# A change to a kernel

A Trainium2 kernel in raw Bass. Each change is traced through the code before it is run; then its result is given, and at the end why.

## The inputs

The reference program's inputs, by name, type and shape:

~~~text
x: float32 [384, 1024]
src: int32 [6528]
dst: int32 [6528]
edge_type_5: int32 [6528]
L0_gnn_edge_type_weights: float32 [4]
L0_gnn_wq: float32 [1024, 1024]
L0_gnn_bq: float32 [1024]
L0_gnn_wk: float32 [1024, 1024]
L0_gnn_bk: float32 [1024]
L0_gnn_wv: float32 [1024, 1024]
L0_gnn_bv: float32 [1024]
L0_gnn_wiq: float32 [1024, 1024]
L0_gnn_biq: float32 [1024]
L0_gnn_wik: float32 [1024, 1024]
L0_gnn_bik: float32 [1024]
L0_gnn_wiv: float32 [1024, 1024]
L0_gnn_biv: float32 [1024]
L0_gnn_wo: float32 [1024, 1024]
L0_gnn_bo: float32 [1024]
L0_ffn_clip_x: float32 [1]
L0_ffn_clip_down: float32 [1]
L0_ffn_w_gate: float32 [352, 1024]
L0_ffn_w_up: float32 [352, 1024]
L0_ffn_w_down: float32 [1024, 352]
~~~

## The kernel

This version passes the check below. Parts that the changes do not touch are left out, as marked.

~~~python
from contextlib import ExitStack
import concourse.bass as bass
from concourse import mybir
F32 = mybir.dt.float32
F32R = mybir.dt.float32r
BF16 = mybir.dt.bfloat16
F16 = mybir.dt.float16
I32 = mybir.dt.int32
ALU = mybir.AluOpType
ACT = mybir.ActivationFunctionType
X_AXIS = mybir.AxisListType.X
AXES = (X_AXIS, mybir.AxisListType.XY)
P = 128
N = 384
NT = N // P
C = 1024
KT = C // P
PAIRS = 8
D = 64
HC = C // 2
E = 6528
EPS = 7
EC = 8 * EPS
ONE_HOT = (7, 6)
I_F = 352
I_TILES = [(0, P), (P, P), (2 * P, I_F - 2 * P)]
IT = len(I_TILES)
RING = 4
STAGE = 2
CV, CIV, CQ, CK, CPAIR, CO = 0, 8, 16, 24, 32, 48
CHUNKS = 56
AHEAD = 2
MAGIC = 1.5 * 2.0 ** 23
NO_EDGE = -1e30
QMAX = 127.0
LN_EPS = 1e-5
SCALE = 1.0 / D ** 0.5
BIAS_V, BIAS_Q, BIAS_K, BIAS_IQ, BIAS_IK, BIAS_IV = (KT * i for i in range(6))
CODE_LOW = -108
def gnn_ffn(nc, x, weights, biases, bias_o, edge_cols, edge_rows, edge_w, clips,
            w_gate_up, w_down, key_rows, down_scale_row, out):
    with ExitStack() as ctx:
        def sb(name, shape, dt):
            return ctx.enter_context(nc.sbuf_tensor(name, shape, dt))
        def sem(name):
            return ctx.enter_context(nc.semaphore(name))
        X = sb("X", [P, NT, C], F32)
        XT = [sb(f"XT{i}", [P, KT, N], F32R) for i in range(2)]
        AT = [sb(f"AT{i}", [P, KT, N], F32R) for i in range(2)]
        QT = [sb(f"QT{i}", [P, KT, N], F32R) for i in range(2)]
        V2 = sb("V2", [P, NT, C], F32)
        stage = sb("stage", [P, STAGE, C], F32)
        ring = [sb(f"ring{i}", [P, RING, C], F32R) for i in range(2)]
        scratch = sb("scratch", [P, 3 * NT * N], F32)
        PT = [[sb(f"PT{h}{i}", [P, NT, N], F32R) for i in range(2)] for h in range(2)]
        QP = [[sb(f"QP{h}{i}", [P, N], F32R) for i in range(2)] for h in range(2)]
        KP = [sb(f"KP{i}", [P, N], F32R) for i in range(2)]
        VP = [sb(f"VP{i}", [P, NT, P], F32R) for i in range(2)]
        guT = sb("guT", [P, KT, 2 * I_F], BF16)
        wdT = sb("wdT", [P, IT, C], BF16)
        ident = sb("ident", [P, P], F32)
# ... lines 62 to 79 left out
        wsc = sb("wsc", [P, 4, 2 * IT], F32)
        kinds = sb("kinds", [P, 4], F32)
        dsc = sb("dsc", [P, 4, KT], F32)
        ds_row = key_row[0:KT, :]
        gmx = sb("gmx", [P, 13], F32)
        nmean = sb("nmean", [P, NT], F32)
        PS = ctx.enter_context(nc.psum_tensor("PS", [P, 8, HC], F32))
        PROJ, TPOSE, SCORE, OUT = 0, 2, 4, 6
        ACC = 4
        key_bc = scratch[:, 0:2 * EPS * P].rearrange("p (b e j) -> p b e j", b=2, e=EPS)
        same = scratch[:, 2 * EPS * P:2 * EPS * P + EPS * P // 2].bitcast(BF16).rearrange("p (e j) -> p e j", e=EPS)
        onehot = scratch[:, 0:EPS * N].bitcast(BF16).rearrange("p (e s n) -> p e s n", e=EPS, s=2)
        gu_in = [V2[:, 0:2, HC:C], scratch[:, 0:C].rearrange("p (b c) -> p b c", b=2)]
        dn_in = [V2[:, 2, HC:HC + I_F], scratch[:, C:C + I_F]]
        at = 2 * EPS * P + EPS * P // 2
        gu_q = scratch[:, at:at + C // 2].bitcast(BF16).rearrange("p (b c) -> p b c", b=2)
        dn_q = scratch[:, at + C // 2:at + C // 2 + I_F // 2].bitcast(BF16)
        SM = [scratch[:, h * NT * N:(h + 1) * NT * N].rearrange("p (t n) -> p t n", t=NT) for h in range(2)]
# ... lines 98 to 107 left out
        iota_i = scratch[:, 3 * C:3 * C + N].bitcast(I32)
        gu_ps = PS[:, 2, :].bitcast(BF16).rearrange("p (k i) -> p k i", k=KT)
        dn_ps = PS[:, 3, :].bitcast(BF16)[:, 0:IT * P].rearrange("p (i o) -> p i o", i=IT)
        WO, GATE, UP, DOWN, RED = (4, 0, 6), (0, 1, 2), (3, 6, 7), (0, 1, 2, 3, 6, 7), ((2, 3), (4, 5))
        def wo_chunk(c):
            if c < RING:
                return [ring[i][:, c, :] for i in range(2)]
            area, at_c = (QT, (c - RING) * C) if c < 7 else (AT, 0)
            return [area[i][:, :, :].rearrange("p k n -> p (k n)")[:, at_c:at_c + C] for i in range(2)]
        def xq_ps(b):
            return PS[:, 4 + b, :].bitcast(BF16)[:, 0:2 * N].rearrange("p (k n) -> p k n", k=2)
        stage_in = [sem(f"stage_in{i}") for i in range(STAGE)]
        w_high = sem("w_high")
        w_low = sem("w_low")
# ... lines 122 to 137 left out
        proj_low = sem("proj_low")
# ... lines 139 to 150 left out
        ffn_evac = sem("ffn_evac")
# ... lines 152 to 155 left out
        exp_done = sem("exp_done")
        p_ready = sem("p_ready")
        vp_high = sem("vp_high")
        vp_low = sem("vp_low")
        o_full = sem("o_full")
        o_high = sem("o_high")
        o_low = sem("o_low")
        soft_in = sem("soft_in")
        ds_turned = sem("ds_turned")
        ds_made = sem("ds_made")
# ... lines 166 to 170 left out
        wo_full = sem("wo_full")
# ... lines 172 to 189 left out
            def __init__(self, eng, s):
                self.eng, self.sem, self.n = eng, s, 0
            def link(self, ins):
                ins.then_inc(self.sem, 1)
                self.n = self.n + 1
            def join(self):
                self.eng.wait_ge(self.sem, self.n)
            def step(self, ins):
                self.link(ins)
                self.join()
        block = ctx.enter_context(nc.Block())
        @block.sync
        def _(sp):
            def load(c, slot):
                sp.dma_start(stage[:, slot, :], weights[bass.ds(c, 1), :, :].rearrange("c p n -> p (c n)")
                             ).then_inc(stage_in[slot], 16)
            def load_ffn(i, j):
                slot = j % 2
                sp.wait_ge(ffn_q, 4 * i + (j + 1))
                if j < IT:
                    sp.dma_start(gu_in[slot], w_gate_up[bass.ds(IT * i + j, 1), :, :].rearrange(
                        "s p (b n) -> p (s b) n", b=2)
                                 ).then_inc(ffn_in[slot], 16)
                sp.dma_start(dn_in[slot], w_down[bass.ds(4 * i + j, 1), :, :].rearrange("s p n -> p (s n)")
                             ).then_inc(ffn_in[slot], 16)
            for t in (0, 2):
                sp.dma_start(X[:, t, :], x[t * P:(t + 1) * P, :]).then_inc(x_in[t], 16)
            for c in range(STAGE):
                load(c, c)
            def chunks(first, last):
                with sp.Fori(first // 2, last // 2) as i:
                    for j in range(2):
                        sp.wait_ge(w_low, 2 * i + (j - 1))
                        load(2 * i + j, j)
            chunks(2, 4)
            sp.wait_ge(t_full, KT)
            load_ffn(0, 0)
            sp.wait_ge(keys_made, 1)
            sp.dma_start(key_rows, key_row[:, :]).then_inc(keys_out, 16)
            sp.wait_ge(keys_out, 16)
            with sp.Fori(0, 4) as i:
                for j in range(2):
                    sp.wait_ge(key_used, 2 * i + (j + 1))
                    sp.dma_start(key_bc[:, j, :, :],
                                 key_rows[bass.ds((2 * i + j) * EPS, EPS), :].unsqueeze(0).to_broadcast([P, EPS, P])
                                 ).then_inc(key_in[j], 16)
                    sp.wait_ge(w_low, 2 * i + (j + 3))
                    load(2 * i + (j + 4), j)
            sp.wait_ge(key_used, 8 + 2)
            load_ffn(0, 1)
            with sp.Fori(0, 1) as i:
                for j in range(4):
                    sp.wait_ge(w_low, 4 * i + (j + 11))
                    load(4 * i + (j + 12), j % STAGE)
                    load_ffn(i + (j + 2) // 4, (j + 2) % 4)
            for j in range(4):
                sp.wait_ge(w_low, j + 15)
                load(j + 16, j % STAGE)
                if j < 2:
                    load_ffn(1, j + 2)
            chunks(20, 38)
            sp.wait_ge(ds_made, 1)
            sp.dma_start(down_scale_row.rearrange("(s p) -> s p", p=P), ds_row[:, :]).then_inc(dsc_out, 16)
            chunks(38, CHUNKS)
            sp.wait_ge(dsc_out, 16)
            sp.wait_ge(w_low, CHUNKS - 1)
            sp.dma_start(ds_bc, down_scale_row.rearrange("(a n) -> a n", a=1).to_broadcast([P, C])
                         ).then_inc(dsbc_in, 16)
# ... lines 258 to 264 left out
        def _(pool):
# ... lines 266 to 282 left out
            def low(c, slot):
                pool.wait_ge(w_high, c + 1)
                pool.tensor_tensor(ring[1][:, slot, :], stage[:, slot % STAGE, :],
                                   ring[0][:, slot, :].bitcast(F32), ALU.subtract).then_inc(w_low, 1)
# ... lines 287 to 298 left out
            for c in range(CPAIR, CPAIR + 6):
                low(c, c % RING)
            def spare_low(c):
                pool.wait_ge(w_high, c + 1)
                high, low_part = wo_chunk(c - CO)
                pool.tensor_tensor(low_part, stage[:, c % STAGE, :], high.bitcast(F32), ALU.subtract).then_inc(w_low, 1)
            def pair_v(u):
                pool.wait_ge(vp_high, u + 1)
                pool.tensor_tensor(VP[1][:, :, :], V2[:, :, bass.ds(u * P, P)],
                                   VP[0][:, :, :].bitcast(F32), ALU.subtract).then_inc(vp_low, 1)
            with pool.Fori(0, 3) as i:
                for b in range(2):
                    pair_v(2 * i + b)
                    low(4 * i + (38 + 2 * b), (2 + 2 * b) % RING)
                    low(4 * i + (39 + 2 * b), (3 + 2 * b) % RING)
            pair_v(6)
            low(50, 2)
            low(51, 3)
            spare_low(52)
            pair_v(7)
            for c in range(53, CHUNKS):
                spare_low(c)
            for t in range(0, 2 * NT, 2):
                pool.wait_ge(d_scaled, t + 1)
                pool.tensor_tensor(X[:, t // 2, 0:HC], X[:, t // 2, 0:HC], V2[:, t // 2, 0:HC], ALU.add
                                   ).then_inc(y_out[0], 1)
        @block.scalar
        def _(act):
# ... lines 327 to 338 left out
            def high(c2, c, slot):
                act.wait_ge(stage_in[slot % STAGE], 16 * (c2 + 1))
                act.wait_ge(w_used, c + 1)
                act.activation(ring[0][:, slot, :], stage[:, slot % STAGE, :], ACT.Copy).then_inc(w_high, 1)
            def spare_high(c):
                act.wait_ge(stage_in[c % STAGE], 16 * (c // 2 + 1))
                act.wait_ge(w_used, RING + (CO if c == CHUNKS - 1 else CO - 1))
                act.activation(wo_chunk(c - CO)[0], stage[:, c % STAGE, :], ACT.Copy).then_inc(w_high, 1)
            def t_take(tau, bank, dst):
                act.wait_ge(t_full, tau + 1)
                act.activation(dst, PS[:, bank, 0:N], ACT.Copy).then_inc(t_high, 1)
# ... lines 350 to 356 left out
            def early(dst, chunk0, bias0):
                with act.Fori(0, 2) as i:
                    for j in range(4):
                        high(2 * i + ((chunk0 + AHEAD + j) // 2), 4 * i + (chunk0 + AHEAD + j), (j + AHEAD) % RING)
                        act.wait_ge(w_used, 4 * i + (RING + chunk0 + j + 1))
                        act.activation(dst[0][:, bass.ds(4 * i + j, 1), :].rearrange("p k n -> p (k n)"),
                                       PS[:, PROJ + j % 2, 0:N], ACT.Identity,
                                       bias=bias[:, bass.ds(4 * i + (bias0 + j), 1)]).then_inc(proj_high, 1)
# ... lines 365 to 388 left out
            def q_high(t):
                act.wait_ge(w_used, 2 * t + (RING + CPAIR + 1))
                for h in range(2):
                    r = slice(h * D, h * D + D)
                    ins = act.activation(QP[h][0][r, :], PS[r, PROJ, 0:N], ACT.Identity,
                                         bias=bias[r, bass.ds(t + BIAS_IQ, 1)])
                ins.then_inc(proj_high, 1)
            def k_high(t):
                act.wait_ge(w_used, 2 * t + (RING + CPAIR + 2))
                act.activation(KP[0][:, :], PS[:, PROJ + 1, 0:N], ACT.Identity,
                               bias=bias[:, bass.ds(t + BIAS_IK, 1)]).then_inc(proj_high, 1)
            def v_high(u):
                act.wait_ge(o_full, 2 * u + 1)
                act.activation(VP[0][:, :, :], V2[:, :, bass.ds(u * P, P)],
                               ACT.Copy).then_inc(vp_high, 1)
            def exps(p, h):
                act.wait_ge(nb_ready, 2 * p + (h + 1))
                for m in range(NT):
                    ins = act.activation(SM[h][:, m, :], SM[h][:, m, :], ACT.Exp, scale=SCALE,
                                         bias=smx[:, 1, h * NT + m:h * NT + m + 1],
                                         accum_out=smx[:, 2, h * NT + m:h * NT + m + 1])
                ins.then_inc(exp_done, 1)
            def o_take(u, h):
                r = slice(h * D, h * D + D)
                act.wait_ge(o_full, 2 * u + (h + 2))
                act.activation(XT[0][r, bass.ds(u, 1), :].rearrange("p k n -> p (k n)"), PS[r, OUT + h, 0:N],
                               ACT.Identity, bias=bias[r, bass.ds(u + BIAS_IV, 1)]).then_inc(o_high, 1)
            def probs_high(u):
                for h in range(2):
                    for m in range(NT):
                        t_take(6 * u + (8 + 3 * h + m), TPOSE + (h * NT + m) % 2, PT[h][0][:, m, :])
            high(17, 34, 2)
            q_high(0)
            high(17, 35, 3)
# ... lines 423 to 425 left out
            exps(0, 1)
            high(18, 36, 0)
            high(18, 37, 1)
            k_high(1)
            def pair(u, split, project, score=True):
                v_high(u)
                probs_high(u)
                if split:
                    high(*split[0])
                o_take(u, 0)
                if score:
                    exps(u + 1, 0)
                if project:
                    q_high(u + 2)
                if score:
                    exps(u + 1, 1)
                o_take(u, 1)
                if split:
                    high(*split[1])
                if project:
                    k_high(u + 2)
            with act.Fori(0, 3) as i:
                for b in range(2):
                    pair(2 * i + b, [(2 * i + (19 + b), 4 * i + (38 + 2 * b), (2 + 2 * b) % RING),
                                     (2 * i + (19 + b), 4 * i + (39 + 2 * b), (3 + 2 * b) % RING)], True)
            pair(6, [(25, 50, 2), (25, 51, 3)], False)
            spare_high(52)
            v_high(7)
            probs_high(7)
            o_take(7, 0)
            spare_high(53)
            o_take(7, 1)
            spare_high(54)
            spare_high(55)
            chain.step(act.activation(rs[:, 4, :], kinds[:, 0:NT], ACT.Sqrt))
            for m in range(NT):
                act.wait_ge(var_ready, NT + m + 1)
                act.activation(rs[:, 1, m:m + 1], rs[:, 0, m:m + 1], ACT.Sqrt).then_inc(root_ready, 1)
                act.activation(V2[:, m, :], X[:, m, :], ACT.Identity, bias=nmean[:, m:m + 1]).then_inc(centred, 1)
            chain.step(act.activation(rs[:, 4, :], kinds[:, 0:NT], ACT.Exp))
            act.wait_ge(centred, NT)
# ... lines 467 to 486 left out
        def _(pe):
# ... lines 488 to 497 left out
            def passes(outs, lhs, rhs, start, stop):
                for n, (a, b) in enumerate(((0, 0), (0, 1), (1, 0))):
                    ins = pe.matmul(outs, lhs[a], rhs[b], start=start and n == 0, stop=stop and n == 2,
                                    skip_group_check=True)
                return ins
            def begin(c, a):
                pe.wait_ge(w_low, c + 1)
                if a is not None:
                    pe.wait_ge(proj_low, a + 1)
            def part(slot, bank, src, ks, after=None, turned=False):
                w = [ring[i][:, slot, :].rearrange("p (k o) -> p k o", k=KT) for i in range(2)]
                for k in ks:
                    if turned:
                        pe.wait_ge(t_low, k + 3)
                    ins = passes(PS[:, PROJ + bank, 0:N], [w[i][:, k, :] for i in range(2)],
                                 [src[i][:, k, :] for i in range(2)], k == 0, k == KT - 1)
                    if after and k < KT - 1:
                        after(k)
                return ins
            def finish(ins):
                ins.then_inc(w_used, 1)
            def project(c, a, slot, src):
                begin(c, a)
                finish(part(slot, slot % 2, src, range(KT)))
# ... lines 522 to 526 left out
            def ffn_turn(i, j):
                pe.wait_ge(ffn_q, 4 * i + (j + 3))
                pe.wait_ge(ffn_evac, 4 * i + (j + 1))
                if j < IT:
                    iw = I_TILES[j][1]
                    for k in range(KT):
                        pe.transpose(gu_ps[:, k, 0:iw], gu_q[0:iw, k // 4, k % 4 * P:(k % 4 + 1) * P], wide[0:iw, 2 * P:2 * P + iw])
                for t, (i0, iw) in enumerate(I_TILES):
                    ins = pe.transpose(dn_ps[0:iw, t, :], dn_q[:, i0:i0 + iw], wide[:, 2 * P:3 * P])
                ins.then_inc(ffn_full, 1)
# ... lines 537 to 547 left out
                                         [w[s][:, k2, :] for s in range(2)], k == 0, k == KT - 1)
                    ins.then_inc(w_used, 1)
                    ffn_turn(i, j)
            pe.wait_ge(ffn_evac, 8 + 1)
            pe.transpose(PS[0:KT, TPOSE, 0:P], dsc[:, 1, :], ident[:, :]).then_inc(ds_turned, 1)
            pe.wait_ge(acc_free, 3 * NT)
            pe.wait_ge(diag_ready, 1)
            for s in range(NT):
                pe.matmul(PS[:, ACC + s, 0:N], diag[:, :], wide[:, (2 - s) * P:(5 - s) * P], start=True, stop=False,
                          skip_group_check=True)
            def edge(e, slot):
                pe.wait_ge(oh_ready, e + 1)
                for s in range(NT):
                    ins = pe.matmul(PS[:, ACC + s, 0:N], onehot[:, slot, 0, s * P:(s + 1) * P],
                                    onehot[:, slot, 1, :], start=False, stop=False, skip_group_check=True)
                ins.then_inc(oh_used, 1)
# ... lines 564 to 572 left out
            with pe.Fori(0, 2) as i:
                for j in range(4):
                    project(4 * i + (CK + j), 4 * i + (16 + j), j, XT)
            pe.wait_ge(proj_low, 24 + 2)
            def score(p, m):
                for h in range(2):
                    pe.wait_ge(s_free, 6 * p + (2 * m + h + 1))
                    passes(PS[:, SCORE + h, 0:N], [QP[h][s][:, m * P:(m + 1) * P] for s in range(2)],
                           [KP[s][:, :] for s in range(2)], True, True).then_inc(s_full, 1)
            def turn_probs(u, h, m):
                if m == 0:
                    pe.wait_ge(p_ready, 2 * u + (h + 1))
                pe.wait_ge(t_low, 6 * u + (8 + 3 * h + m + 1))
                for n in range(NT):
                    ins = pe.transpose(PS[:, TPOSE + (h * NT + m) % 2, n * P:(n + 1) * P],
                                       SM[h][:, n, m * P:(m + 1) * P], ident[:, :])
                ins.then_inc(t_full, 1)
            def weigh(u, h):
                pe.wait_ge(vp_low, u + 1)
                pe.wait_ge(t_low, 6 * u + (8 + 3 * h + 3 + 2))
                pe.wait_ge(o_low, 2 * u + (h + 1))
                for m in range(NT):
                    ins = passes(PS[:, OUT + h, 0:N], [VP[s][:, m, :] for s in range(2)],
                                 [PT[h][s][:, m, :] for s in range(2)], m == 0, m == NT - 1)
                ins.then_inc(o_full, 1)
            project(32, 24, 0, QT)
            project(33, 25, 1, AT)
            pe.wait_ge(proj_low, 26 + 2)
            begin(34, 26)
            score(0, 0)
            part(2, 0, QT, range(0, 4))
            score(0, 1)
            finish(part(2, 0, QT, range(4, 8)))
            score(0, 2)
            project(35, 27, 3, AT)
            def pair(u, c0, slot0, scores=True, proj=True):
                a0 = 2 * u + 28
                turn_probs(u, 0, 0)
                turn_probs(u, 0, 1)
                if proj:
                    begin(c0, a0)
                    part(slot0, 0, QT, range(0, 3))
                turn_probs(u, 0, 2)
                turn_probs(u, 1, 0)
                if proj:
                    part(slot0, 0, QT, range(3, 6))
                turn_probs(u, 1, 1)
                turn_probs(u, 1, 2)
                if proj:
                    finish(part(slot0, 0, QT, range(6, 8)))
                if scores:
                    pe.wait_ge(proj_low, a0 + 2)
                    score(u + 1, 0)
                weigh(u, 0)
                if scores:
                    score(u + 1, 1)
                if proj:
                    begin(c0 + 1, a0 + 1)
                    part(slot0 + 1, 1, AT, range(0, 3))
                if scores:
                    score(u + 1, 2)
                if proj:
                    part(slot0 + 1, 1, AT, range(3, 6))
                weigh(u, 1)
                if proj:
                    finish(part(slot0 + 1, 1, AT, range(6, 8)))
            with pe.Fori(0, 3) as i:
                for b in range(2):
                    pair(2 * i + b, 4 * i + (36 + 2 * b), 2 * b)
            pair(6, None, None, True, False)
            pair(7, None, None, False, False)
            for m in range(NT):
                for hf in range(2):
                    for j in range(4):
                        if m == 0:
                            pe.wait_ge(w_low, CO + 4 * hf + j + 1)
                        if m == 0 and hf == 0:
                            pe.wait_ge(o_low, 4 * (j + 1) + 2)
                        w = [chunk[:, :].rearrange("p (k o) -> p k o", k=2) for chunk in wo_chunk(4 * hf + j)]
                        for k2 in range(2):
                            k = 2 * j + k2
                            ins = passes(PS[:, WO[m] + hf, :], [XT[i][:, k, m * P:(m + 1) * P] for i in range(2)],
                                         [w[i][:, k2, :] for i in range(2)], k == 0, k == KT - 1)
                    ins.then_inc(wo_full, 1)
            def reduce_max(n):
                row, all_rows = RED[n]
                for i in range(3):
                    pe.wait_ge(red_t, 3 * n + i + 1)
                    ins = pe.transpose(PS[0:1, row, i * P:(i + 1) * P], gmx[:, 4 * n + i:4 * n + i + 1], ident[:, :])
                ins.then_inc(red_b, 1)
                pe.wait_ge(red_m, n + 1)
                pe.matmul(PS[:, all_rows, 0:1], ones[:, :], gmx[0:1, 8:9], start=True, stop=True).then_inc(red_b, 1)
            reduce_max(0)
            def turn_ints(k):
                pe.wait_ge(xq_ready, k // 2 * NT + NT)
                if k >= 2:
                    pe.wait_ge(xqt_evac, k - 1)
                for k2 in range(2):
                    for m in range(NT):
                        cs = slice((k % 2 * 2 + k2) * P, (k % 2 * 2 + k2 + 1) * P)
                        ins = pe.transpose(xq_ps(k % 2)[:, k2, m * P:(m + 1) * P], xq[k // 2][:, m, cs],
                                           wide[:, 2 * P:3 * P])
                ins.then_inc(xqt_full, 1)
# ... lines 676 to 696 left out
        def _(dve):
# ... lines 698 to 706 left out
            def moments(m):
                for g in range(2):
                    chain.link(dve.bn_stats(stats[:, m, g, :], X[:, m, g * HC:(g + 1) * HC]))
                chain.join()
                chain.step(dve.bn_aggr(mv[:, m, :], stats[:, m, :, :].rearrange("p a b -> p (a b)")))
                dve.tensor_scalar(rs[:, 0, m:m + 1], mv[:, m, 1:2], LN_EPS, None, ALU.add).then_inc(var_ready, 1)
            def norm(n, m):
                v, root, inv, two = (rs[:, c, m:m + 1] for c in range(4))
                dve.wait_ge(root_ready, NT * n + m + 1)
                chain.step(dve.reciprocal(inv, root))
                chain.step(dve.scalar_tensor_tensor(two, inv, v, root, ALU.mult, ALU.add))
                chain.step(dve.tensor_scalar(two, two, 0.5, None, ALU.mult))
                chain.step(dve.reciprocal(inv, two))
                dve.tensor_scalar(V2[:, m, :], X[:, m, :], mv[:, m, 0:1], inv,
                                  ALU.subtract, ALU.mult).then_inc(y_ready, 1)
# ... lines 722 to 730 left out
            def t_rest(tau, bank, high, low):
                dve.wait_ge(t_high, tau + 1)
                dve.tensor_tensor(low, PS[:, bank, 0:N], high.bitcast(F32), ALU.subtract).then_inc(t_low, 1)
            for k in range(KT):
                t_rest(k, k, XT[0][:, k, :], XT[1][:, k, :])
            SRC, DST, KEY, TYP, NEG, VAL = range(6)
# ... lines 737 to 755 left out
            def tile_low(a, k, b, dst, col):
                dve.wait_ge(proj_high, a + 1)
                at_k = [dst[s][:, bass.ds(k, 1), :].rearrange("p k n -> p (k n)") for s in range(2)]
                dve.scalar_tensor_tensor(at_k[1], PS[:, PROJ + b, 0:N], bias[:, bass.ds(col, 1)],
                                         at_k[0].bitcast(F32), ALU.add, ALU.subtract).then_inc(proj_low, 1)
            dve.wait_ge(small_in, 3 * 16)
            def to_ints(both, turned):
                for src, _, sc, col in both:
                    chain.link(dve.tensor_reduce(sc[:, 0, col], src, AXES[len(src.shape) - 2], ALU.max, apply_absolute_value=True))
                chain.join()
                for _, _, sc, col in both:
                    chain.link(dve.tensor_scalar(sc[:, 1, col], sc[:, 0, col], 1.0 / QMAX, None, ALU.mult))
                chain.join()
                for _, _, sc, col in both:
                    chain.link(dve.reciprocal(sc[:, 2, col], sc[:, 1, col]))
                chain.join()
                for src, _, sc, col in both:
                    chain.link(dve.tensor_scalar(src, src, sc[:, 2, col], MAGIC, ALU.mult, ALU.add))
                chain.join()
                dve.wait_ge(ffn_evac, turned)
                for src, q, _, _ in both:
                    ins = dve.tensor_scalar(q, src, MAGIC, None, ALU.subtract)
                ins.then_inc(ffn_q, 1)
            def later_edge(s, b, n):
                dve.wait_ge(key_in[b], n)
                cols = bass.ds(s * EPS, EPS) if not isinstance(s, int) else slice(s * EPS, (s + 1) * EPS)
                dve.wait_ge(key_used, s + 2)
                chain.step(dve.tensor_tensor(same[:, :, :], key_bc[:, b, :, :],
                                             ecol[:, KEY, cols].unsqueeze(2).to_broadcast([P, EPS, P]),
                                             ALU.is_equal))
                chain.step(dve.tensor_tensor(same[:, :, :], same[:, :, :],
                                             tri[:, :].unsqueeze(1).to_broadcast([P, EPS, P]), ALU.mult))
                dve.tensor_reduce(dup[:, cols], same[:, :, :], X_AXIS, ALU.max).then_inc(key_used, 1)
            def ffn_step(i, j):
                dve.wait_ge(ffn_in[j % 2], [64 * i + 32, 48 * i + 32, 64 * i + 64, 48 * i + 48][j])
                gu = [(gu_in[j % 2], gu_q, wsc, bass.ds(IT * i + j, 1))] if j < IT else []
                to_ints(gu + [(dn_in[j % 2], dn_q, dsc, bass.ds(4 * i + j, 1))], 4 * i + (j + 1))
            base = chain.n
            with dve.Fori(0, 3) as i:
                for b in range(2):
# ... lines 796 to 806 left out
            chain.step(dve.tensor_tensor(ecol[:, VAL, :], ecol[:, VAL, :], dup[:, :], ALU.mult))
            for s in range(1, 8):
                ffn_step(s // 4, s % 4)
            dve.wait_ge(ds_turned, 1)
            dve.tensor_copy(ds_row[:, :], PS[0:KT, TPOSE, 0:P]).then_inc(ds_made, 1)
            dve.wait_ge(ffn_full, 8)
            def one_hot(first, before, n):
                for s in range(n):
                    e = first + s
                    dve.wait_ge(oh_used, before + (min(s, ONE_HOT[1] - 1) + 1 + EPS))
                    dve.tensor_scalar(onehot[:, s, 0, :], iota[:, :], ecol[:, SRC, bass.ds(e, 1)],
                                      ecol[:, VAL, bass.ds(e, 1)], ALU.is_equal, ALU.mult)
                    dve.tensor_scalar(onehot[:, s, 1, :], iota[:, :], ecol[:, DST, bass.ds(e, 1)],
                                      None, ALU.is_equal).then_inc(oh_ready, 1)
            def q_tile(s, b):
                tile_low(s + 8, s, b, QT, s + BIAS_Q)
            ROUND = sum(ONE_HOT)
# ... lines 824 to 849 left out
                tile_low(2 * w + 17, 2 * w + 1, 1, AT, 2 * w + (BIAS_K + 1))
                chain.step(dve.tensor_tensor(mask, mask, SM[1], ALU.add))
            chain.n = base + 8
            def q_low(t):
                dve.wait_ge(proj_high, 2 * t + 25)
                for h in range(2):
                    r = slice(h * D, h * D + D)
                    ins = dve.scalar_tensor_tensor(QP[h][1][r, :], PS[r, PROJ, 0:N], bias[r, bass.ds(t + BIAS_IQ, 1)],
                                                   QP[h][0][r, :].bitcast(F32), ALU.add, ALU.subtract)
                ins.then_inc(proj_low, 1)
            def k_low(t):
                dve.wait_ge(proj_high, 2 * t + 26)
                dve.scalar_tensor_tensor(KP[1][:, :], PS[:, PROJ + 1, 0:N], bias[:, bass.ds(t + BIAS_IK, 1)],
                                         KP[0][:, :].bitcast(F32), ALU.add, ALU.subtract).then_inc(proj_low, 1)
            def masked(p, m):
                for h in range(2):
                    dve.wait_ge(s_full, 6 * p + (2 * m + h + 1))
                    dve.sem_inc(s_seen, 1)
                    dve.tensor_tensor_reduce(SM[h][:, m, :], PS[:, SCORE + h, 0:N], mask[:, m, :], 1.0, -3e38,
                                             ALU.add, ALU.max, smx[:, 0, h * NT + m:h * NT + m + 1]
                                             ).then_inc(s_free, 1)
            def negate(p):
                dve.wait_ge(s_free, 6 * p + (6 + 2))
                for h in range(2):
                    hs = slice(h * NT, (h + 1) * NT)
                    dve.tensor_scalar(smx[:, 1, hs], smx[:, 0, hs], -SCALE, None, ALU.mult).then_inc(nb_ready, 1)
            def normalise(p, h):
                hs = slice(h * NT, (h + 1) * NT)
                dve.wait_ge(exp_done, 2 * p + (h + 1))
                chain.step(dve.reciprocal(smx[:, 3, hs], smx[:, 2, hs]))
                for m in range(NT):
                    ins = dve.tensor_scalar(SM[h][:, m, :], SM[h][:, m, :], smx[:, 3, h * NT + m:h * NT + m + 1],
                                            None, ALU.mult)
                ins.then_inc(p_ready, 1)
            def o_rest(u, h):
                r = slice(h * D, h * D + D)
                at_u = [XT[s][r, bass.ds(u, 1), :].rearrange("p k n -> p (k n)") for s in range(2)]
                dve.wait_ge(o_high, 2 * u + (h + 1))
                dve.scalar_tensor_tensor(at_u[1], PS[r, OUT + h, 0:N], bias[r, bass.ds(u + BIAS_IV, 1)],
                                         at_u[0].bitcast(F32), ALU.add, ALU.subtract).then_inc(o_low, 1)
            q_low(0)
            k_low(0)
            masked(0, 0)
            masked(0, 1)
            masked(0, 2)
            negate(0)
            q_low(1)
            normalise(0, 0)
            normalise(0, 1)
            k_low(1)
            def pair(u, scores=True, proj=True):
                for h in range(2):
                    for m in range(NT):
                        t_rest(6 * u + (8 + 3 * h + m), TPOSE + (h * NT + m) % 2, PT[h][0][:, m, :], PT[h][1][:, m, :])
                if scores:
                    masked(u + 1, 0)
                    masked(u + 1, 1)
                    masked(u + 1, 2)
                    negate(u + 1)
                o_rest(u, 0)
                if proj:
                    q_low(u + 2)
                if scores:
                    normalise(u + 1, 0)
                    normalise(u + 1, 1)
                o_rest(u, 1)
                if proj:
                    k_low(u + 2)
            base = chain.n
            with dve.Fori(0, 3) as i:
                for b in range(2):
                    chain.n = 4 * i + (base + 2 * b)
                    pair(2 * i + b)
            chain.n = base + 12
            pair(6, True, False)
            pair(7, False, False)
            def greatest(n):
                row, all_rows = RED[n]
                dve.wait_ge(red_b, 2 * n + 1)
                dve.tensor_reduce(gmx[0:1, 8:9], PS[0:1, row, 0:3 * P], X_AXIS, ALU.max).then_inc(red_m, 1)
                dve.wait_ge(red_b, 2 * n + 2)
                chain.step(dve.tensor_tensor(gmx[:, 9 + n:10 + n], PS[:, all_rows, 0:1], clip[:, 2, n:n + 1], ALU.mult))
# ... lines 932 to 968 left out
            def round_off(src, dst):
                chain.step(dve.tensor_scalar(src, src, QMAX, -QMAX - 1.0, ALU.min, ALU.max))
                return dve.tensor_scalar(dst, src, MAGIC, MAGIC, ALU.add, ALU.subtract)
# ... lines 972 to 1004 left out
NAMES = ["x", "weights", "biases", "bias_o", "edge_cols", "edge_rows", "edge_w", "clips",
# ... lines 1006 to 1010 left out
    def tiles(w):
        return np.asarray(w).reshape(KT, P, KT, P).transpose(0, 3, 2, 1).reshape(KT, P, C)
    def halves(w):
        return np.asarray(w).reshape(2, HC, 4, 2, P).transpose(0, 2, 4, 3, 1).reshape(8, P, C)
# ... lines 1015 to 1033 left out
def kernel(**inputs):
# ... lines 1035 to 1039 left out
    args = [nc.dram_tensor(f"in_{n}", arrays[f"in_{n}"].shape, mybir.dt.from_np(arrays[f"in_{n}"].dtype),
                           kind="ExternalInput").ap() for n in NAMES]
    key_rows = nc.dram_tensor("key_rows", (EC, P), F32, kind="Internal").ap()
    down_scale_row = nc.dram_tensor("down_scale_row", (C,), F32, kind="Internal").ap()
    out = nc.dram_tensor("out", (N, C), F32, kind="ExternalOutput").ap()
# ... lines 1045 to 1048 left out
~~~

## The check

Each version is built for the chip and then run in the instruction-level simulator with its race detector on. The run must end, and the outputs must be finite and agree with the reference within bounds. A version can fail by a data race, a semaphore race, a deadlock, NaN or inf, wrong values, a read of memory that it has not written, or a refusal by the build. The simulator fills memory that was never written with NaN and refuses most reads of bytes that still belong to an earlier tile.

## Change 1, to the kernel above

~~~diff
--- before.py
+++ after.py
@@ -89,8 +89,8 @@
         key_bc = scratch[:, 0:2 * EPS * P].rearrange("p (b e j) -> p b e j", b=2, e=EPS)
         same = scratch[:, 2 * EPS * P:2 * EPS * P + EPS * P // 2].bitcast(BF16).rearrange("p (e j) -> p e j", e=EPS)
         onehot = scratch[:, 0:EPS * N].bitcast(BF16).rearrange("p (e s n) -> p e s n", e=EPS, s=2)
-        gu_in = [V2[:, 0:2, HC:C], scratch[:, 0:C].rearrange("p (b c) -> p b c", b=2)]
-        dn_in = [V2[:, 2, HC:HC + I_F], scratch[:, C:C + I_F]]
+        gu_in = [V2[:, 0:2, HC:C], scratch[:, 0:C].rearrange("p (b c) -> p b c", b=2), V2[:, 0:2, 0:HC]]
+        dn_in = [V2[:, 2, HC:HC + I_F], scratch[:, C:C + I_F], V2[:, 2, 0:I_F]]
         at = 2 * EPS * P + EPS * P // 2
         gu_q = scratch[:, at:at + C // 2].bitcast(BF16).rearrange("p (b c) -> p b c", b=2)
         dn_q = scratch[:, at + C // 2:at + C // 2 + I_F // 2].bitcast(BF16)
@@ -108,7 +108,7 @@
         iota_i = scratch[:, 3 * C:3 * C + N].bitcast(I32)
         gu_ps = PS[:, 2, :].bitcast(BF16).rearrange("p (k i) -> p k i", k=KT)
         dn_ps = PS[:, 3, :].bitcast(BF16)[:, 0:IT * P].rearrange("p (i o) -> p i o", i=IT)
-        WO, GATE, UP, DOWN, RED = (4, 0, 6), (0, 1, 2), (3, 6, 7), (0, 1, 2, 3, 6, 7), ((2, 3), (4, 5))
+        WO, GATE, UP, DOWN, RED = (0, 4, 6), (0, 1, 2), (3, 6, 7), (0, 1, 2, 3, 6, 7), ((2, 3), (4, 5))
         def wo_chunk(c):
             if c < RING:
                 return [ring[i][:, c, :] for i in range(2)]
@@ -156,6 +156,7 @@
         exp_done = sem("exp_done")
         p_ready = sem("p_ready")
         vp_high = sem("vp_high")
+        vp_seen = sem("vp_seen")
         vp_low = sem("vp_low")
         o_full = sem("o_full")
         o_high = sem("o_high")
@@ -206,11 +207,12 @@
             def load_ffn(i, j):
                 slot = j % 2
                 sp.wait_ge(ffn_q, 4 * i + (j + 1))
+                buf = 2 if (i, j) == (0, 1) else slot
                 if j < IT:
-                    sp.dma_start(gu_in[slot], w_gate_up[bass.ds(IT * i + j, 1), :, :].rearrange(
+                    sp.dma_start(gu_in[buf], w_gate_up[bass.ds(IT * i + j, 1), :, :].rearrange(
                         "s p (b n) -> p (s b) n", b=2)
                                  ).then_inc(ffn_in[slot], 16)
-                sp.dma_start(dn_in[slot], w_down[bass.ds(4 * i + j, 1), :, :].rearrange("s p n -> p (s n)")
+                sp.dma_start(dn_in[buf], w_down[bass.ds(4 * i + j, 1), :, :].rearrange("s p n -> p (s n)")
                              ).then_inc(ffn_in[slot], 16)
             for t in (0, 2):
                 sp.dma_start(X[:, t, :], x[t * P:(t + 1) * P, :]).then_inc(x_in[t], 16)
@@ -224,6 +226,7 @@
             chunks(2, 4)
             sp.wait_ge(t_full, KT)
             load_ffn(0, 0)
+            load_ffn(0, 1)
             sp.wait_ge(keys_made, 1)
             sp.dma_start(key_rows, key_row[:, :]).then_inc(keys_out, 16)
             sp.wait_ge(keys_out, 16)
@@ -236,17 +239,11 @@
                     sp.wait_ge(w_low, 2 * i + (j + 3))
                     load(2 * i + (j + 4), j)
             sp.wait_ge(key_used, 8 + 2)
-            load_ffn(0, 1)
-            with sp.Fori(0, 1) as i:
-                for j in range(4):
-                    sp.wait_ge(w_low, 4 * i + (j + 11))
-                    load(4 * i + (j + 12), j % STAGE)
-                    load_ffn(i + (j + 2) // 4, (j + 2) % 4)
-            for j in range(4):
-                sp.wait_ge(w_low, j + 15)
-                load(j + 16, j % STAGE)
-                if j < 2:
-                    load_ffn(1, j + 2)
+            for s in range(2, 8):
+                sp.wait_ge(w_low, s + 9)
+                load(s + 10, s % STAGE)
+                load_ffn(s // 4, s % 4)
+            chunks(18, 20)
             chunks(20, 38)
             sp.wait_ge(ds_made, 1)
             sp.dma_start(down_scale_row.rearrange("(s p) -> s p", p=P), ds_row[:, :]).then_inc(dsc_out, 16)
@@ -303,7 +300,10 @@
                 high, low_part = wo_chunk(c - CO)
                 pool.tensor_tensor(low_part, stage[:, c % STAGE, :], high.bitcast(F32), ALU.subtract).then_inc(w_low, 1)
             def pair_v(u):
+                pool.wait_ge(o_full, 2 * u + 1)
+                pool.tensor_copy(VP[0][:, :, :], V2[:, :, bass.ds(u * P, P)]).then_inc(vp_high, 1)
                 pool.wait_ge(vp_high, u + 1)
+                pool.sem_inc(vp_seen, 1)
                 pool.tensor_tensor(VP[1][:, :, :], V2[:, :, bass.ds(u * P, P)],
                                    VP[0][:, :, :].bitcast(F32), ALU.subtract).then_inc(vp_low, 1)
             with pool.Fori(0, 3) as i:
@@ -311,12 +311,11 @@
                     pair_v(2 * i + b)
                     low(4 * i + (38 + 2 * b), (2 + 2 * b) % RING)
                     low(4 * i + (39 + 2 * b), (3 + 2 * b) % RING)
+            low(50, 2)
             pair_v(6)
-            low(50, 2)
             low(51, 3)
-            spare_low(52)
             pair_v(7)
-            for c in range(53, CHUNKS):
+            for c in range(52, CHUNKS):
                 spare_low(c)
             for t in range(0, 2 * NT, 2):
                 pool.wait_ge(d_scaled, t + 1)
@@ -397,10 +396,6 @@
                 act.wait_ge(w_used, 2 * t + (RING + CPAIR + 2))
                 act.activation(KP[0][:, :], PS[:, PROJ + 1, 0:N], ACT.Identity,
                                bias=bias[:, bass.ds(t + BIAS_IK, 1)]).then_inc(proj_high, 1)
-            def v_high(u):
-                act.wait_ge(o_full, 2 * u + 1)
-                act.activation(VP[0][:, :, :], V2[:, :, bass.ds(u * P, P)],
-                               ACT.Copy).then_inc(vp_high, 1)
             def exps(p, h):
                 act.wait_ge(nb_ready, 2 * p + (h + 1))
                 for m in range(NT):
@@ -413,10 +408,9 @@
                 act.wait_ge(o_full, 2 * u + (h + 2))
                 act.activation(XT[0][r, bass.ds(u, 1), :].rearrange("p k n -> p (k n)"), PS[r, OUT + h, 0:N],
                                ACT.Identity, bias=bias[r, bass.ds(u + BIAS_IV, 1)]).then_inc(o_high, 1)
-            def probs_high(u):
-                for h in range(2):
-                    for m in range(NT):
-                        t_take(6 * u + (8 + 3 * h + m), TPOSE + (h * NT + m) % 2, PT[h][0][:, m, :])
+            def probs_high(u, first, last):
+                for n in range(first, last):
+                    t_take(6 * u + (8 + n), TPOSE + n % 2, PT[n // NT][0][:, n % NT, :])
             high(17, 34, 2)
             q_high(0)
             high(17, 35, 3)
@@ -426,34 +420,36 @@
             exps(0, 1)
             high(18, 36, 0)
             high(18, 37, 1)
+            probs_high(0, 0, 2)
             k_high(1)
-            def pair(u, split, project, score=True):
-                v_high(u)
-                probs_high(u)
-                if split:
-                    high(*split[0])
+            def pair(u, half, c, slot, project=True):
+                probs_high(u, 2, 6)
+                high(half, c, slot)
                 o_take(u, 0)
-                if score:
-                    exps(u + 1, 0)
+                exps(u + 1, 0)
                 if project:
                     q_high(u + 2)
-                if score:
-                    exps(u + 1, 1)
+                exps(u + 1, 1)
                 o_take(u, 1)
-                if split:
-                    high(*split[1])
                 if project:
                     k_high(u + 2)
+                probs_high(u + 1, 0, 2)
+                high(half, c + 1, slot + 1)
             with act.Fori(0, 3) as i:
                 for b in range(2):
-                    pair(2 * i + b, [(2 * i + (19 + b), 4 * i + (38 + 2 * b), (2 + 2 * b) % RING),
-                                     (2 * i + (19 + b), 4 * i + (39 + 2 * b), (3 + 2 * b) % RING)], True)
-            pair(6, [(25, 50, 2), (25, 51, 3)], False)
+                    pair(2 * i + b, 2 * i + (19 + b), 4 * i + (38 + 2 * b), (2 + 2 * b) % RING)
+            high(25, 50, 2)
+            probs_high(6, 2, 6)
+            high(25, 51, 3)
+            o_take(6, 0)
+            exps(7, 0)
             spare_high(52)
-            v_high(7)
-            probs_high(7)
+            exps(7, 1)
+            o_take(6, 1)
+            probs_high(7, 0, 2)
+            spare_high(53)
+            probs_high(7, 2, 6)
             o_take(7, 0)
-            spare_high(53)
             o_take(7, 1)
             spare_high(54)
             spare_high(55)
@@ -548,8 +544,6 @@
                                          [w[s][:, k2, :] for s in range(2)], k == 0, k == KT - 1)
                     ins.then_inc(w_used, 1)
                     ffn_turn(i, j)
-            pe.wait_ge(ffn_evac, 8 + 1)
-            pe.transpose(PS[0:KT, TPOSE, 0:P], dsc[:, 1, :], ident[:, :]).then_inc(ds_turned, 1)
             pe.wait_ge(acc_free, 3 * NT)
             pe.wait_ge(diag_ready, 1)
             for s in range(NT):
@@ -573,7 +567,8 @@
             with pe.Fori(0, 2) as i:
                 for j in range(4):
                     project(4 * i + (CK + j), 4 * i + (16 + j), j, XT)
-            pe.wait_ge(proj_low, 24 + 2)
+            pe.wait_ge(ffn_evac, 8 + 1)
+            pe.transpose(PS[0:KT, TPOSE, 0:P], dsc[:, 1, :], ident[:, :]).then_inc(ds_turned, 1)
             def score(p, m):
                 for h in range(2):
                     pe.wait_ge(s_free, 6 * p + (2 * m + h + 1))
@@ -597,63 +592,83 @@
                 ins.then_inc(o_full, 1)
             project(32, 24, 0, QT)
             project(33, 25, 1, AT)
+            begin(34, 26)
+            part(2, 0, QT, range(0, 4))
             pe.wait_ge(proj_low, 26 + 2)
-            begin(34, 26)
             score(0, 0)
-            part(2, 0, QT, range(0, 4))
+            part(2, 0, QT, range(4, 6))
             score(0, 1)
-            finish(part(2, 0, QT, range(4, 8)))
+            finish(part(2, 0, QT, range(6, 8)))
             score(0, 2)
-            project(35, 27, 3, AT)
-            def pair(u, c0, slot0, scores=True, proj=True):
+            begin(35, 27)
+            part(3, 1, AT, range(0, 6))
+            turn_probs(0, 0, 0)
+            turn_probs(0, 0, 1)
+            finish(part(3, 1, AT, range(6, 8)))
+            def pair(u, c0, slot0):
                 a0 = 2 * u + 28
-                turn_probs(u, 0, 0)
-                turn_probs(u, 0, 1)
-                if proj:
-                    begin(c0, a0)
-                    part(slot0, 0, QT, range(0, 3))
+                begin(c0, a0)
+                part(slot0, 0, QT, range(0, 3))
                 turn_probs(u, 0, 2)
                 turn_probs(u, 1, 0)
-                if proj:
-                    part(slot0, 0, QT, range(3, 6))
+                part(slot0, 0, QT, range(3, 6))
                 turn_probs(u, 1, 1)
                 turn_probs(u, 1, 2)
-                if proj:
-                    finish(part(slot0, 0, QT, range(6, 8)))
-                if scores:
-                    pe.wait_ge(proj_low, a0 + 2)
-                    score(u + 1, 0)
+                finish(part(slot0, 0, QT, range(6, 8)))
+                pe.wait_ge(proj_low, a0 + 2)
+                score(u + 1, 0)
                 weigh(u, 0)
-                if scores:
-                    score(u + 1, 1)
-                if proj:
-                    begin(c0 + 1, a0 + 1)
-                    part(slot0 + 1, 1, AT, range(0, 3))
-                if scores:
-                    score(u + 1, 2)
-                if proj:
-                    part(slot0 + 1, 1, AT, range(3, 6))
+                score(u + 1, 1)
+                begin(c0 + 1, a0 + 1)
+                part(slot0 + 1, 1, AT, range(0, 2))
+                score(u + 1, 2)
+                part(slot0 + 1, 1, AT, range(2, 6))
                 weigh(u, 1)
-                if proj:
-                    finish(part(slot0 + 1, 1, AT, range(6, 8)))
+                finish(part(slot0 + 1, 1, AT, range(6, 8)))
+                turn_probs(u + 1, 0, 0)
+                turn_probs(u + 1, 0, 1)
             with pe.Fori(0, 3) as i:
                 for b in range(2):
                     pair(2 * i + b, 4 * i + (36 + 2 * b), 2 * b)
-            pair(6, None, None, True, False)
-            pair(7, None, None, False, False)
+            def output(m, hf, j):
+                w = [chunk[:, :].rearrange("p (k o) -> p k o", k=2) for chunk in wo_chunk(4 * hf + j)]
+                if m == 0:
+                    pe.wait_ge(w_low, CO + 4 * hf + j + 1)
+                    pe.wait_ge(o_low, 4 * (j + 1) + 2)
+                for k2 in range(2):
+                    k = 2 * j + k2
+                    ins = passes(PS[:, WO[m] + hf, :], [XT[i][:, k, m * P:(m + 1) * P] for i in range(2)],
+                                 [w[i][:, k2, :] for i in range(2)], k == 0, k == KT - 1)
+                if j == 3:
+                    ins.then_inc(wo_full, 1)
+            turn_probs(6, 0, 2)
+            turn_probs(6, 1, 0)
+            pe.wait_ge(proj_low, 42)
+            score(7, 0)
+            turn_probs(6, 1, 1)
+            turn_probs(6, 1, 2)
+            score(7, 1)
+            weigh(6, 0)
+            score(7, 2)
+            weigh(6, 1)
+            output(0, 0, 0)
+            output(0, 0, 1)
+            turn_probs(7, 0, 0)
+            turn_probs(7, 0, 1)
+            output(0, 0, 2)
+            turn_probs(7, 0, 2)
+            turn_probs(7, 1, 0)
+            output(0, 1, 0)
+            turn_probs(7, 1, 1)
+            turn_probs(7, 1, 2)
+            output(0, 1, 1)
+            weigh(7, 0)
+            weigh(7, 1)
+            output(0, 1, 2)
             for m in range(NT):
                 for hf in range(2):
-                    for j in range(4):
-                        if m == 0:
-                            pe.wait_ge(w_low, CO + 4 * hf + j + 1)
-                        if m == 0 and hf == 0:
-                            pe.wait_ge(o_low, 4 * (j + 1) + 2)
-                        w = [chunk[:, :].rearrange("p (k o) -> p k o", k=2) for chunk in wo_chunk(4 * hf + j)]
-                        for k2 in range(2):
-                            k = 2 * j + k2
-                            ins = passes(PS[:, WO[m] + hf, :], [XT[i][:, k, m * P:(m + 1) * P] for i in range(2)],
-                                         [w[i][:, k2, :] for i in range(2)], k == 0, k == KT - 1)
-                    ins.then_inc(wo_full, 1)
+                    for j in range(3 if m == 0 else 0, 4):
+                        output(m, hf, j)
             def reduce_max(n):
                 row, all_rows = RED[n]
                 for i in range(3):
@@ -788,8 +803,9 @@
                 dve.tensor_reduce(dup[:, cols], same[:, :, :], X_AXIS, ALU.max).then_inc(key_used, 1)
             def ffn_step(i, j):
                 dve.wait_ge(ffn_in[j % 2], [64 * i + 32, 48 * i + 32, 64 * i + 64, 48 * i + 48][j])
-                gu = [(gu_in[j % 2], gu_q, wsc, bass.ds(IT * i + j, 1))] if j < IT else []
-                to_ints(gu + [(dn_in[j % 2], dn_q, dsc, bass.ds(4 * i + j, 1))], 4 * i + (j + 1))
+                buf = 2 if (i, j) == (0, 1) else j % 2
+                gu = [(gu_in[buf], gu_q, wsc, bass.ds(IT * i + j, 1))] if j < IT else []
+                to_ints(gu + [(dn_in[buf], dn_q, dsc, bass.ds(4 * i + j, 1))], 4 * i + (j + 1))
             base = chain.n
             with dve.Fori(0, 3) as i:
                 for b in range(2):
@@ -807,8 +823,6 @@
             chain.step(dve.tensor_tensor(ecol[:, VAL, :], ecol[:, VAL, :], dup[:, :], ALU.mult))
             for s in range(1, 8):
                 ffn_step(s // 4, s % 4)
-            dve.wait_ge(ds_turned, 1)
-            dve.tensor_copy(ds_row[:, :], PS[0:KT, TPOSE, 0:P]).then_inc(ds_made, 1)
             dve.wait_ge(ffn_full, 8)
             def one_hot(first, before, n):
                 for s in range(n):
@@ -850,6 +864,8 @@
                 tile_low(2 * w + 17, 2 * w + 1, 1, AT, 2 * w + (BIAS_K + 1))
                 chain.step(dve.tensor_tensor(mask, mask, SM[1], ALU.add))
             chain.n = base + 8
+            dve.wait_ge(ds_turned, 1)
+            dve.tensor_copy(ds_row[:, :], PS[0:KT, TPOSE, 0:P]).then_inc(ds_made, 1)
             def q_low(t):
                 dve.wait_ge(proj_high, 2 * t + 25)
                 for h in range(2):
@@ -893,36 +909,39 @@
             masked(0, 1)
             masked(0, 2)
             negate(0)
+            normalise(0, 0)
             q_low(1)
-            normalise(0, 0)
             normalise(0, 1)
+            def probs_low(u, first, last):
+                for n in range(first, last):
+                    t_rest(6 * u + (8 + n), TPOSE + n % 2, PT[n // NT][0][:, n % NT, :], PT[n // NT][1][:, n % NT, :])
+            probs_low(0, 0, 2)
             k_low(1)
-            def pair(u, scores=True, proj=True):
-                for h in range(2):
-                    for m in range(NT):
-                        t_rest(6 * u + (8 + 3 * h + m), TPOSE + (h * NT + m) % 2, PT[h][0][:, m, :], PT[h][1][:, m, :])
-                if scores:
-                    masked(u + 1, 0)
-                    masked(u + 1, 1)
-                    masked(u + 1, 2)
-                    negate(u + 1)
+            def pair(u, proj=True):
+                probs_low(u, 2, 6)
+                masked(u + 1, 0)
+                masked(u + 1, 1)
+                masked(u + 1, 2)
+                negate(u + 1)
                 o_rest(u, 0)
+                normalise(u + 1, 0)
                 if proj:
                     q_low(u + 2)
-                if scores:
-                    normalise(u + 1, 0)
-                    normalise(u + 1, 1)
+                normalise(u + 1, 1)
                 o_rest(u, 1)
                 if proj:
                     k_low(u + 2)
+                probs_low(u + 1, 0, 2)
             base = chain.n
             with dve.Fori(0, 3) as i:
                 for b in range(2):
                     chain.n = 4 * i + (base + 2 * b)
                     pair(2 * i + b)
             chain.n = base + 12
-            pair(6, True, False)
-            pair(7, False, False)
+            pair(6, False)
+            probs_low(7, 2, 6)
+            o_rest(7, 0)
+            o_rest(7, 1)
             def greatest(n):
                 row, all_rows = RED[n]
                 dve.wait_ge(red_b, 2 * n + 1)
~~~

### Trace

1. Hunks in order.
 - `gu_in`/`dn_in` gain a third buffer in `V2[:, :, 0:HC]`; `WO` becomes (0, 4, 6); semaphore `vp_seen` is added.
 - sync: `load_ffn(0, 1)` moves ahead of the key DMA into buffer 2, and the loads of chunks 12 to 19 are re-rolled.
 - pool: `pair_v` now makes `VP[0]` too; `low(50)` and `spare_low(52)` move.
 - scalar: `v_high` is gone; `probs_high` is split 2 + 4; the tail is reordered.
 - tensor: the `dsc` transpose moves after the CK projections, a `proj_low` wait of 26 goes, the pair schedule is skewed, and `output` interleaves with pairs 6 and 7.
 - vector: `buf` in `ffn_step`, the `ds_row` copy moves, `probs_low` is split, `normalise` moves before `q_low`.

2. Third FFN buffer. Shapes: `V2[:, 0:2, 0:HC]` is [128, 2, 512] and `V2[:, 2, 0:I_F]` is [128, 352], equal to the others. `load_ffn(0,1)` waits `ffn_q` 2. `ffn_turn(0,0)` waits 3 after one vector step, so the base is 2 and the wait needs no step. `ffn_in[1]` gets 32, then 48, 80 and 96, which matches `[.., 48*i+32, .., 48*i+48]`. Both sides choose buffer 2 for (0,1) only.

3. Does anything else write V2's low half while it holds FFN data? The IV projection accumulates a half over j = 0..3 and can be evacuated only after j = 3. Before chunk j = 3, tensor runs `ffn_turn(0,2)`, which waits `ffn_q` 5, so steps (0,0), (0,1) and (0,2) are over. The earlier content is released by `sp.wait_ge(t_full, KT)`, already used for the high half. Aliases declared in lines 98 to 107 are left out.

4. Re-rolled loads. The rule is `w_low >= c - 1` for chunk c. s = 2: wait 11, load 12, slot 0, then ffn (0,2). s = 7: wait 16, load 17, slot 1, then (1,3). `chunks(18, 20)` waits 17 and 18. The sequence and the counts are as before. `load_ffn(0,3)` into scratch still follows `key_used` 10 and `ffn_q` 4.

5. The `dsc` transpose. It writes bank 2 after `ffn_evac` 9. The next writer of bank 2 is `turn_probs(0,0,0)`, which waits `p_ready` 1; the vector engine raises that in `normalise(0,0)`, after its `ds_row` copy, and its queue is strict FIFO. Could sync block? It waits `ds_made` only after chunk 37, and tensor needs just chunk 31 before the transpose. The removed vector wait was near the one-hot writes over `gu_q`, but `ffn_full` 8 remains and covers those transposes.

6. The removed wait `proj_low` 26. `begin` waits a + 1 with base 2. Project 32 reads QT, complete at tile 15, and waits 25. Project 33 reads AT, whose last tile 23 needs count 26, and `begin(33, 25)` waits exactly 26. `score(0,0)` waits 28, which is tile 25, k(0). Closed.

7. `pair_v` on Pool. `tensor_copy` reads SBUF V2 and writes SBUF F32R, legal for Pool. Overwriting VP needs the earlier weigh finished: `o_full` base 1, wait 2u+1; u = 0 waits 1, u = 3 waits 7 (weigh(2,1)), u = 7 waits 15 (weigh(6,1)). The subtract waits `vp_high` u+1 on the copy's own completion, which covers the Trainium skill's warning that Pool instructions are no barrier between Q7 cores.

8. For u = 0 that `o_full` wait is met by the base, so who orders the V2 evacuation before Pool's read? Pool first runs `low(37)`, waiting `w_high` 38. Scalar's `high(37)` waits `w_used` 38, and tensor passed `acc_free` before the edges and those projections. V2 writes from either engine are therefore ordered.

9. Steady loop, u = 2. Tensor enters with turns n = 0, 1 already issued, and `begin(40, 32)` needs `proj_low` 33, tile 30 = q(3). Turn n = 2 needs `t_low` 23 = base 2 + 20 + 1, so n = 0 has been taken. `score(3,0)` waits 34, k(3). `masked(3,0)` overwrites SM only after `probs_low(2,2,6)`, hence after all six turns. `q_high(4)` stays behind `exps(3,0)`, which needs every score of pair 3. `k_high(4)` waits for chunk 41, finished after `score(3,2)`.

10. PT reuse: `probs_high(3,0,2)` follows `o_take(2,0)` and `o_take(2,1)`, so both weighs have read PT. Could the skew deadlock? Scalar's `high(43)` waits behind turn (3,0,1), and tensor reaches that turn after chunk 41, whose high and low parts belong to scalar and pool pair 1. Chunk 42's high comes after `probs_high(2,2,6)`. No cycle. In the prologue, `k_high(1)` follows the two takes, and tensor finishes chunk 35 after the same two turns.

11. Vector chain: `normalise` gives two steps per pair; `4*i + (base + 2*b)` and `base + 12` still hold.

12. Tail. `proj_low` 42 = 2 + 40 tiles, so PROJ banks 0 and 1 have been read before `output(0,0,0)` writes bank 0. `score(7,1)` waits for `masked(7,0)`, which needs turns up to (6,1,2), issued before it. `output(0,0,2)` needs `o_low` 14, pairs 0 to 5. `output(0,1,0)` needs `w_low` 53: `spare_low(52)` stands after `pair_v(7)`, which waits for weigh(6,1), issued earlier. `output(0,1,1)` needs chunk 53; its high precedes `probs_high(7,2,6)` and needs `low(51)` for its stage slot, which stands before `pair_v(7)`. `output(0,1,2)` needs chunk 54, high after `o_take(7,1)`; weigh(7,1) is issued before. No cycle.

13. Bank use: m = 0 takes banks 0 and 1, the turns 2 and 3, weigh 6 and 7; each output group starts once in its own bank. m = 1 writes banks 4 and 5 after `o_low` 18, past every masked read in vector order; m = 2 writes 6 and 7 after both `o_take` and `o_rest`. `wo_full` is raised only at j = 3, order unchanged. The readers of `WO[m]` stand in left-out lines. Spare chunks enter QT after `w_used` for chunk 46 and AT after 47, as their waits state.

14. Forecast: no fault found. The riskiest new access is Pool's read of V2 and write of `VP[0]`, closed by `pool.wait_ge(o_full, 2 * u + 1)` and the `w_high` chain; after it the V2 low-half buffer, closed by the `ffn_q` wait in `ffn_turn`. What remains is hidden aliases. A pass is expected.

Verdict before the run: it passes the check (chance of passing: 80 in 100).

### Result

The version passed the check.

## Why change 1 passed

A near version deadlocked:

~~~text
DeadlockException: Deadlock detected!
simulate(): machine quiescent with 19 timeline(s) still parked — deadlock:
  Core 0: DVE waits for PE, PE waits for DVE.
  The program has branches, so an instruction said to be still to come may never run.
  Core 0: DVE is stuck at I-3291 (TensorCopy, kernel.py:827): ds_turned (Sem151) is 0 and must be >= 1. PE I-2061 (Matmult, kernel.py:571) would add 1, but comes 315 instructions after I-1662, where PE is stuck.
  Core 0: PE is stuck at I-1662 (Matmult, kernel.py:555): oh_ready (Sem129) is 0 and mu
~~~

From that version to this one:

~~~diff
--- before.py
+++ after.py
@@ -824,6 +824,4 @@
             for s in range(1, 8):
                 ffn_step(s // 4, s % 4)
-            dve.wait_ge(ds_turned, 1)
-            dve.tensor_copy(ds_row[:, :], PS[0:KT, TPOSE, 0:P]).then_inc(ds_made, 1)
             dve.wait_ge(ffn_full, 8)
             def one_hot(first, before, n):
@@ -867,4 +865,6 @@
                 chain.step(dve.tensor_tensor(mask, mask, SM[1], ALU.add))
             chain.n = base + 8
+            dve.wait_ge(ds_turned, 1)
+            dve.tensor_copy(ds_row[:, :], PS[0:KT, TPOSE, 0:P]).then_inc(ds_made, 1)
             def q_low(t):
                 dve.wait_ge(proj_high, 2 * t + 25)
~~~

The place most easily broken is the pair of moves for `ds_turned`. This change issues the tensor engine's `dsc` transpose after the edge matmuls and the CK projections. The vector engine's wait had to move past the one-hot work as well.

In the near version the wait still stood before `one_hot`. The message shows the cycle. DVE sits at `TensorCopy` with `ds_turned` 0. The transpose that would add 1 comes 315 instructions after the matmul where PE is stuck. PE is stuck with `oh_ready` 0, and `edge` waits `oh_ready` at `e + 1`. Only `one_hot` is printed raising `oh_ready`, and it stood behind DVE's wait.

The deciding rule comes from the code and the message: an engine's program halts at an unmet wait, so the increments its peer needs must stand before that wait.

Hunk 1 removes the wait and the copy from before `dve.wait_ge(ffn_full, 8)`. Hunk 2 puts them after `chain.n = base + 8`, past the one-hots and the last AT tile. PE can then reach its transpose. The copy still stands before `normalise(0, 0)`, whose `p_ready` gates `turn_probs(0, 0, 0)`, the next writer of bank 2. Sync's `ds_made` wait comes after chunk 37, while PE needs chunks only to 31.

The trace in hindsight. The forecast was right. Step 5 came nearest: it placed the `ds_row` copy before `normalise(0,0)` and showed that sync cannot block. It never asked whether DVE's wait stands behind the one-hots that PE needs before its transpose, which is the cycle the near version met. The counts recomputed include `ffn_in[1]` 32, 48, 80, 96; `proj_low` 33, 34 and 42; `t_low` 23; `o_full` 1, 7, 15; and `w_low` 53. Steps 3, 8 and 13 lean partly on left-out lines: the IV loop, the V2 evacuation and the readers of `WO[m]`. The pass settles their doubts about aliases and order for the simulator only; the chip was not run.

To carry over. When a producer instruction is moved later on one engine, list every wait the producer now stands behind, and check that the engine waiting for its result issues the increments for those waits before its own wait.
